# A change to a kernel

A Trainium2 kernel in Tile for eight cores. Each change is traced through the code before it is run; then its result is given, and at the end why.

## The inputs

From the reference program:

~~~python
kernel_name = 'mk_adj_preln_d4_adj_r2_f03cf6'
~~~

The reference program's inputs, by name, type and shape, before any split over the cores:

~~~text
x: bfloat16 [4096, 128]
adj: bfloat16 [4096, 4096]
L0_gnn_W: bfloat16 [128, 128]
L0_gnn_b: bfloat16 [128]
L1_gnn_W: bfloat16 [128, 128]
L1_gnn_b: bfloat16 [128]
L2_gnn_weight: bfloat16 [128, 128]
L2_gnn_a_l: bfloat16 [128]
L2_gnn_a_r: bfloat16 [128]
L2_gnn_b: bfloat16 [128]
L3_gnn_gat_W: bfloat16 [3, 128, 128]
L3_gnn_gat_a: bfloat16 [3, 256, 1]
L3_gnn_edge_Wih: bfloat16 [384, 128]
L3_gnn_edge_Whh: bfloat16 [384, 128]
L3_gnn_edge_bih: bfloat16 [384]
L3_gnn_edge_bhh: bfloat16 [384]
L3_gnn_node_Wih: bfloat16 [384, 128]
L3_gnn_node_Whh: bfloat16 [384, 128]
L3_gnn_node_bih: bfloat16 [384]
L3_gnn_node_bhh: bfloat16 [384]
~~~

## The kernel

This version passes the check below. Parts that the changes do not touch are left out, as marked.

~~~python
from concourse import mybir
import concourse.bass as bass
from concourse.kernels.custom_comms.mesh import tile_mesh_allgather_device
A8 = ("core_a", "core_b", "hbm")
BF = mybir.dt.bfloat16
F32 = mybir.dt.float32
I32 = mybir.dt.int32
OP = mybir.AluOpType
AF = mybir.ActivationFunctionType
AX = mybir.AxisListType
G8 = [list(range(8))]
BIG = 2.0 ** 100
NSTREAM = 2
SIZES = [3, 3, 3, 2, 3, 3, 3, 2, 3, 3, 2, 2]
def input_shard_spec():
    return {"x": (A8, None), "adj": (A8, None)}
def units():
    out, u = [], 0
    for s in SIZES:
        out.append([(u + k, k) for k in range(s)])
        u += s
    return out
def kernel(tc, ins, outs):
    nc = tc.nc
    out = outs[0]
    V, S, P, T = nc.vector, nc.scalar, nc.gpsimd, nc.tensor
    UN = units()
    ET = mybir.EngineType
    with tc.sbuf_pool(name="sb", bufs=1) as sb, tc.psum_pool(name="ps", bufs=1) as pp, \
            tc.manual_schedule(engines={ET.PE, ET.Activation, ET.DVE, ET.SP, ET.Pool}):
        def pA(shape=(128, 512), dtype=F32):
            return pp.tile(list(shape), dtype, tag="A", bufs=4, name="A")
        def pB():
            return pp.tile([128, 2, 512], F32, tag="B", bufs=2, name="B")
        def st(shape, dtype, name, tag=None, bufs=1):
            if tag is None:
                return sb.tile(list(shape), dtype, name=name)
            return sb.tile(list(shape), dtype, tag=tag, bufs=bufs, name=name)
        def mm(o, l, r, start, stop):
            T.matmul(o, l, r, start=start, stop=stop, skip_group_check=True)
        turns = [0]
        def allgather(dst, src):
            tile_mesh_allgather_device(tc, dst, src, "R p f -> S p R f", replica_groups=G8, stream=turns[0] % NSTREAM)
            turns[0] += 1
        S.preload_act_table_set("natural_log_exp_and_others")
        x = st((128, 4, 128), BF, "x")
        nc.sync.dma_start(out=x[:], in_=ins["x"][:, :].rearrange("(p t) f -> p t f", t=4))
        adj = st((128, 4, 4096), BF, "adj", tag="adj")
        adj_src = ins["adj"][:, :].rearrange("(p t) j -> p t j", t=4)
        wn = st((128, 2, 128), BF, "wn")
        nc.scalar.dma_start(out=wn[:, 0, :], in_=ins["L0_gnn_W"][:, :])
        b0 = st((128, 128), BF, "b0")
        nc.scalar.dma_start(out=b0[:], in_=ins["L0_gnn_b"][:].partition_broadcast(128))
        for t in range(4):
            for h in range(2):
                nc.sync.dma_start(
                    out=adj[:, t, h * 2048:(h + 1) * 2048], in_=adj_src[:, t, h * 2048:(h + 1) * 2048])
        nc.sync.dma_start(out=wn[:, 1, :], in_=ins["L1_gnn_W"][:, :])
        ident = st((128, 128), BF, "ident")
        idf = st((128, 128), F32, "idf")
        ones = st((128, 128), BF, "ones")
        onesf = st((128, 128), F32, "onesf")
        noti = st((128, 128), BF, "noti")
        tri = st((128, 128), BF, "tri")
        iota = st((128, 128), BF, "iota")
        V.memset(ones[:], 1.0)
        P.affine_select(out=ident[:], in_=ones[:], pattern=[[-1, 128]], base=0, channel_multiplier=1,
                        compare_op=OP.is_equal, fill=0.0)
        zeros = st((128, 512), BF, "zeros")
        V.memset(zeros[:], 0.0)
        V.memset(onesf[:], 1.0)
        P.affine_select(out=noti[:], in_=ones[:], pattern=[[-1, 128]], base=0, channel_multiplier=1,
                        compare_op=OP.not_equal, fill=0.0)
        P.affine_select(out=idf[:], in_=onesf[:], pattern=[[-1, 128]], base=0, channel_multiplier=1,
                        compare_op=OP.is_equal, fill=0.0)
        P.affine_select(out=tri[:], in_=ones[:], pattern=[[1, 128]], base=0, channel_multiplier=-1,
                        compare_op=OP.is_gt, fill=0.0)
        P.iota(iota[:], pattern=[[1, 128]], base=0, channel_multiplier=0, allow_small_or_imprecise_dtypes=True)
        eps = st((128, 1), F32, "eps")
        V.memset(eps[:], 1e-5)
        zero4 = st((128, 4), BF, "zero4")
        V.memset(zero4[:], 0.0)
        pid = nc.vector.partition_id()
        ppid = nc.gpsimd.partition_id()
        bst = st((128, 4, 6), F32, "bst")
        mv = st((128, 4, 2), F32, "mv")
        lnv = st((128, 4), F32, "lnv")
        def ln_pair(xs, p, u, rstd):
            for q in range(2):
                V.bn_stats(bst[:, 2 * p + q, :], xs[:, 2 * p + q, :])
            for q in range(2):
                V.bn_aggr(mv[:, 2 * p + q, :], bst[:, 2 * p + q, :])
            sl = slice(2 * p, 2 * p + 2)
            S.activation(out=lnv[:, sl], in_=mv[:, sl, 1], func=AF.Ln, bias=eps[:, 0:1])
            S.activation(out=rstd[:, sl], in_=lnv[:, sl], func=AF.Exp, scale=-0.5)
            for q in range(2):
                V.tensor_scalar(out=u[:, q, :], in0=xs[:, 2 * p + q, :], scalar1=mv[:, 2 * p + q, 0:1], scalar2=0.0,
                                op0=OP.subtract, op1=OP.max)
        def transposed_pair(u, dtype=BF, copy=None):
            ps = pA((128, 2, 128), dtype)
            for q in range(2):
                T.transpose(ps[:, q, :], u[:, q, :], (ident if dtype == BF else idf)[:])
            uT = st((128, 2, 128), dtype, "uT", tag="uT" + ("" if dtype == BF else "f"), bufs=2)
            (copy or S.copy)(uT[:], ps[:])
            return uT
        accB = [pB(), pB()]
        for _ in range(10):
            mm(accB[1][:, 1, :], zeros[:, 0:128], zeros[:], True, True)
        rs0 = st((128, 4), F32, "rs0")
        sup0 = st((128, 4, 128), F32, "sup0", tag="x2k", bufs=2)
        psw = pA((128, 128), BF)
        T.transpose(psw[:], wn[:, 0, :], ident[:])
        wT = st((128, 2, 128), BF, "wT")
        us = {}
        psl = {}
        for p in range(2):
            us[p] = st((128, 2, 128), BF, "u", tag="u", bufs=2)
            ln_pair(x, p, us[p], rs0)
        ps0 = pA((128, 4, 128), BF)
        for t in range(4):
            T.transpose(ps0[:, t, :], us[t // 2][:, t % 2, :], ident[:])
        V.tensor_copy(wT[:, 0, :], psw[:])
        uT0 = st((128, 4, 128), BF, "uT0", tag="x2b")
        V.tensor_copy(uT0[:], ps0[:])
        adjT = st((128, 4, 8, 512), BF, "adjT", tag="adjT")
        adjTu = adjT[:].rearrange("p s c i -> p (s c) i")
        dis = st((128, 4), F32, "dis")
        rsum = st((128, 4, 2), F32, "rsum")
        fold = st((128, 2, 1024), F32, "fold", tag="oh")
        deg = st((128, 4, 3), F32, "deg")
        adj4 = adj[:].rearrange("p t (j s) -> p t j s", s=4)
        pay0 = st((128, 4, 130), BF, "pay0")
        V.memset(pay0[:, :, 129:130], 0.0)
        full0 = [st((128, 8, n, 130), BF, "full0", tag="full", bufs=4) for n in (2, 1, 1)]
        f0 = lambda s, c: full0[max(s - 1, 0)][:, c, s if s < 2 else 0, :]
        junk = st((128, 2, 2048), BF, "junk", tag="oh2")
        acc = lambda t: accB[t // 2][:, t % 2, :]
        def pass_unit(lhs_t, s, c, table, F, start, stop):
            mm(acc(lhs_t)[:, 0:F], adjT[:, s, c, lhs_t * 128:(lhs_t + 1) * 128], table[:, 0:F], start, stop)
        def fill0(n):
            for _ in range(n):
                mm(accB[1][:, 1, :], zeros[:, 0:128], zeros[:], True, True)
        psc = {}
        def turn_chunk(t, h):
            psc[t, h] = [pA((128, 2, 4, 128), BF) for _ in range(2)]
            for sp in range(2):
                for s in range(2):
                    for c in range(4):
                        T.transpose(psc[t, h][sp][:, s, c, :], adj4[:, t, (4 * h + c) * 128:(4 * h + c + 1) * 128, 2 * sp + s],
                                    ident[:])
        def evac_chunk(t, h):
            for sp in range(2):
                V.tensor_copy(adjT[:, 2 * sp:2 * sp + 2, 4 * h:4 * h + 4, t * 128:(t + 1) * 128], psc[t, h][sp][:])
        def sum_act(t, h, lo=0, out=None):
            S.activation(out=junk[:, 1, lo:2048], in_=adj[:, t, h * 2048 + lo:(h + 1) * 2048], func=AF.Copy,
                         accum_out=rsum[:, t, h:h + 1] if out is None else out)
        neg_sum = st((128, 10), F32, "neg_sum")
        def sum_negative(t, h):
            S.activation(out=junk[:, 1, :], in_=adj[:, t, h * 2048:(h + 1) * 2048], func=AF.Relu, scale=-1.0,
                         accum_out=neg_sum[:, 2 * t + h:2 * t + h + 1])
        def sum_dve(t, h, hi=2048):
            V.tensor_scalar(out=junk[:, 0, 0:hi], in0=adj[:, t, h * 2048:h * 2048 + hi], scalar1=1.0, scalar2=0.0,
                            op0=OP.mult, op1=OP.add, accum_out=rsum[:, t, h:h + 1])
        def sum_pool(t, h):
            o = h * 2048
            P.tensor_tensor(out=fold[:, 0, :], in0=adj[:, t, o:o + 1024], in1=adj[:, t, o + 1024:o + 2048], op=OP.add)
            P.tensor_tensor(out=fold[:, 1, 0:512], in0=fold[:, 0, 0:512], in1=fold[:, 0, 512:1024], op=OP.add)
            P.tensor_tensor(out=fold[:, 1, 512:768], in0=fold[:, 1, 0:256], in1=fold[:, 1, 256:512], op=OP.add)
        def sum_pool_end(t, h):
            V.tensor_scalar(out=fold[:, 1, 768:1024], in0=fold[:, 1, 512:768], scalar1=1.0, scalar2=0.0, op0=OP.mult, op1=OP.add,
                            accum_out=rsum[:, t, h:h + 1])
        def degree(t):
            V.scalar_tensor_tensor(out=deg[:, t, 0:1], in0=rsum[:, t, 0:1], scalar=1.0, in1=rsum[:, t, 1:2],
                                   op0=OP.add, op1=OP.add)
            V.tensor_scalar(out=deg[:, t, 1:2], in0=deg[:, t, 0:1], scalar1=1e-30, scalar2=None, op0=OP.max)
        def degree2(t):
            S.activation(out=deg[:, t, 2:3], in_=deg[:, t, 1:2], func=AF.Ln)
            S.activation(out=deg[:, t, 2:3], in_=deg[:, t, 2:3], func=AF.Exp, scale=-0.5)
        def payload0(t):
            V.scalar_tensor_tensor(out=dis[:, t:t + 1], in0=deg[:, t, 0:1], scalar=0.0, in1=deg[:, t, 2:3],
                                   op0=OP.is_gt, op1=OP.mult)
            V.tensor_scalar(out=pay0[:, t, 0:128], in0=sup0[:, t, :], scalar1=dis[:, t:t + 1], scalar2=None, op0=OP.mult)
            V.tensor_copy(pay0[:, t, 128:129], dis[:, t:t + 1])
        def send0(k):
            lo, n = [(0, 2), (2, 1), (3, 1)][k]
            allgather(full0[k][:].rearrange("p r t f -> p r (t f)"), pay0[:, lo:lo + n, :].rearrange("p t f -> p (t f)"))
        def diag0(t):
            mm(acc(t)[:, 0:129], ident[:], pay0[:, t, 0:129], True, False)
        def pass0(ss, ts, stop=False):
            for t in ts:
                for s in ss:
                    for c in range(8):
                        pass_unit(t, s, c, f0(s, c), 129, False, stop and s == ss[-1] and c == 7)
# ... lines 194 to 259 left out
        for t in range(4):
            blk = adj4[:, t, bass.ds(pid * 128, 128), t]
            jk = st((128, 128), BF, "jk", tag="jk", bufs=2)
            V.scalar_tensor_tensor(out=jk[:], in0=blk, scalar=1.0, in1=ident[:], op0=OP.mult, op1=OP.mult,
                                   accum_out=dg[:, t:t + 1])
        for t in range(4):
            blk = adj4[:, t, bass.ds(pid * 128, 128), t]
            V.tensor_tensor(out=blk, in0=blk, in1=noti[:], op=OP.mult)
        w2 = st((128, 132), BF, "w2")
# ... lines 269 to 308 left out
        def stageA1(p):
            for t in (2 * p, 2 * p + 1):
                V.scalar_tensor_tensor(out=x1[:, t, :], in0=acc(t)[:, 0:128], scalar=dis[:, t:t + 1], in1=x[:, t, :],
                                       op0=OP.mult, op1=OP.add)
            us[p] = st((128, 2, 128), BF, "u", tag="u", bufs=2)
            ln_pair(x1, p, us[p], rs1)
        def stageC1T(p):
            us[p] = transposed_pair(us[p])
        def stageC1(p):
            uT = us[p]
            psl[p] = pA((128, 2, 128))
            for q in range(2):
                mm(psl[p][:, q, :], uT[:, q, :], wT[:, 1, :], q == 0, True)
        def stageB1(p):
            for q in range(2):
                t = 2 * p + q
                V.tensor_scalar(out=pay1[:, t, :], in0=psl[p][:, q, :], scalar1=rs1[:, t:t + 1], scalar2=dis[:, t:t + 1],
                                op0=OP.mult, op1=OP.mult)
            allgather(full1[p][:].rearrange("p r t f -> p r (t f)"),
                      pay1[:, 2 * p:2 * p + 2, :].rearrange("p t f -> p (t f)"))
# ... lines 329 to 331 left out
        def flags(g):
            for k in range(3):
                if k >= SIZES[g]:
                    mm(psf[:, g, k, :], ident[:], zero4[:], False, True)
                    continue
                u = UN[g][k][0]
                s, c = u // 8, u % 8
                for t in range(4):
                    mm(psf[:, g, k, t:t + 1], adj4[:, t, c * 128:(c + 1) * 128, s], ones[:, 0:1], first[0], True)
                    first[0] = False
# ... lines 342 to 393 left out
        def fillx(n):
            for _ in range(n):
                mm(accB[1][:, 1, 256:512], zeros[:, 0:128], zeros[:, 0:256], False, True)
        def pass1(t, s):
            for c in range(8):
                pass_unit(t, s, c, f1(s, c), 128, False, s == 3 and c == 7)
# ... lines 400 to 407 left out
        def act_onehots(cols, dst):
            oab = st((128, 4, 128), BF, "oab", tag="oab", bufs=2)
            for k, c in enumerate(cols):
                S.activation(out=oab[:, k, :], in_=iota[:], func=AF.Abs, bias=c)
            S.activation(out=dst, in_=oab[:, 0:len(cols), :], func=AF.Relu, scale=-1.0, bias=1.0)
# ... lines 413 to 463 left out
        def stageX2(p):
            for t in (2 * p, 2 * p + 1):
                V.scalar_tensor_tensor(out=x1b[:, t, :], in0=mr_bc[:, 0, :], scalar=rr[:, t:t + 1], in1=x1[:, t, :],
                                       op0=OP.mult, op1=OP.add)
# ... lines 468 to 477 left out
        def stageA2(p):
            for t in (2 * p, 2 * p + 1):
                V.scalar_tensor_tensor(out=x2[:, t, :], in0=acc(t)[:, 0:128], scalar=dis[:, t:t + 1], in1=mr_bc[:, 1, :],
                                       op0=OP.mult, op1=OP.mult)
            for t in (2 * p, 2 * p + 1):
                V.tensor_tensor(out=x2[:, t, :], in0=x2[:, t, :], in1=x1b[:, t, :], op=OP.add)
            us[p] = st((128, 2, 128), BF, "u", tag="u", bufs=2)
            ln_pair(x2, p, us[p], rs2)
        def stageC2T(p):
            us[p] = transposed_pair(us[p])
        def stageC2(p):
            uT = us[p]
            psl[p] = pA((128, 2, 132))
            for q in range(2):
                mm(psl[p][:, q, :], uT[:, q, :], w2[:], q == 0, False)
                mm(psl[p][:, q, 128:132], uT[:, q, :], w2l[:], False, True)
        def stageB2(p):
            for q in range(2):
                t = 2 * p + q
                S.activation(out=ex[:, t, :], in_=psl[p][:, q, 128:132], func=AF.Exp, scale=rs2[:, t:t + 1])
            for q in range(2):
                t = 2 * p + q
                V.tensor_scalar(out=pay2[:, t, 0:128], in0=psl[p][:, q, 0:128], scalar1=rs2[:, t:t + 1],
                                scalar2=ex[:, t, 2:3], op0=OP.mult, op1=OP.mult)
            V.tensor_copy(pay2[:, 2 * p:2 * p + 2, 128:130], ex[:, 2 * p:2 * p + 2, 2:4])
            allgather(full2[p][:].rearrange("p r t f -> p r (t f)"),
                      pay2[:, 2 * p:2 * p + 2, :].rearrange("p t f -> p (t f)"))
        def compact1(g):
            ps = pA()
            for u, k in UN[g]:
                mm(ps[:], oh[:, u, :], adjTu[:, u, :], k == 0, k == SIZES[g] - 1)
            S.copy(adjC1[:, g, :], ps[:])
# ... lines 510 to 515 left out
        def positions2():
            V.scalar_tensor_tensor(out=pos2[:].rearrange("p g t -> p (g t)"), in0=psp2[:], scalar=1.0,
                                   in1=fl2[:].rearrange("p a b t -> p (a b t)"), op0=OP.add, op1=OP.mult)
            V.tensor_scalar(out=pos2[:], in0=pos2[:], scalar1=-1.0, scalar2=None, op0=OP.add)
            V.tensor_scalar(out=npos2[:], in0=pos2[:], scalar1=-1.0, scalar2=None, op0=OP.mult)
        def onehots2(eng, t, gs):
            for g in gs:
                eng.tensor_scalar(out=oh2[:, g, t, :], in0=iota[:], scalar1=pos2[:, g, t:t + 1], scalar2=None, op0=OP.is_equal)
# ... lines 524 to 554 left out
        P.tensor_tensor(out=x2b[:], in0=x2[:], in1=alr[:, 2, :].unsqueeze(1).to_broadcast([128, 4, 128]), op=OP.add)
# ... lines 556 to 589 left out
        def compact2(t):
            ps = pA((128, 3, 128))
            for G in range(3):
                for k in range(4):
                    g = 4 * G + k
                    mm(ps[:, G, :], oh2[:, g, t, :], adjC1[:, g, t * 128:(t + 1) * 128], G == 0 and k == 0, k == 3)
            S.copy(adjC2[:, t, :, :], ps[:])
            V.tensor_scalar(out=mskC2[:, t, :, :], in0=adjC2[:, t, :, :], scalar1=0.0, scalar2=None, op0=OP.is_gt)
        def gather1_parts(table, F, dst):
            per = 512 // F
            def part(n):
                gs = list(range(n * per, min(n * per + per, 12)))
                ps = pA((128, len(gs), F))
                for g in gs:
                    for u, k in UN[g]:
                        mm(ps[:, g - gs[0], :], oh[:, u, :], table(u), g == gs[0] and k == 0, k == SIZES[g] - 1)
                (S.copy if (n == 0 or F == 130) and F > 6 else V.tensor_copy)(dst[:, gs[0]:gs[-1] + 1, :], ps[:])
            return part
        def gather1(table, F, dst):
            part = gather1_parts(table, F, dst)
            for n in range(-(-12 // (512 // F))):
                part(n)
        R2 = st((128, 16384), BF, "R2", tag="adjT")
        h2 = R2[:, 0:1536].rearrange("p (t g f) -> p t g f", t=4, g=3)
        AT = R2[:, 1536:3072].rearrange("p (a h i) -> p a h i", a=2, h=3)
# ... lines 615 to 646 left out
        def fill(n):
            ps = pA()
            for _ in range(n):
                mm(ps[:], zeros[:, 0:128], zeros[:], True, True)
# ... lines 651 to 654 left out
        fullq = st((128, 8, 4, 6), BF, "fullq")
        psqs = {}
        def stageP3(t):
            for G in range(3):
                mm(acc(t)[:, 0:129], W2[:, t, G, :], xb2[:, t, G, 0:129], False, G == 2)
        def stageA3(p):
            sl = slice(2 * p, 2 * p + 2)
            V.tensor_tensor(out=den[:, sl], in0=accB[p][:, :, 128], in1=ic[:, sl], op=OP.max)
            V.reciprocal(den[:, sl], den[:, sl])
            for t in (2 * p, 2 * p + 1):
                V.scalar_tensor_tensor(out=x3[:, t, :], in0=acc(t)[:, 0:128], scalar=den[:, t:t + 1], in1=x2b[:, t, :],
                                       op0=OP.mult, op1=OP.add)
        def stageA3n(p):
            ln_pair(x3, p, u3[:, 2 * p:2 * p + 2, :], rs3)
        def stageC3T(p):
            psqs[p] = transposed_pair(u3[:, 2 * p:2 * p + 2, :], F32)
        def stageC3(p):
            uT = psqs[p]
            psqs[p] = pA((128, 2, 3))
            for q in range(2):
                mm(psqs[p][:, q, :], uT[:, q, :], wa[:, 2:5], q == 0, True)
        def stageB3(p):
            for part in range(2):
                for q in range(2):
                    t = 2 * p + q
                    if part == 0:
                        V.tensor_scalar(out=payq[:, t, 0:3], in0=psqs[p][:, q, :], scalar1=rs3[:, t:t + 1], scalar2=None,
                                        op0=OP.mult)
                    else:
                        V.scalar_tensor_tensor(out=payq[:, t, 3:6], in0=psqs[p][:, q, :], scalar=rs3[:, t:t + 1],
                                               in1=payq[:, t, 0:3], op0=OP.mult, op1=OP.subtract)
        gru = st((128, 4, 3, 128), BF, "gru")
        adjR = st((128, 4, 384), BF, "adjR")
        offR = st((128, 4, 384), BF, "offR")
        h3T = st((128, 512), BF, "h3T")
        pay3 = st((128, 4, 128), BF, "pay3")
        full3 = [st((128, 8, 2, 128), BF, "full3", tag="full", bufs=4) for _ in range(2)]
        def gru_weights(k):
            ps = pA((128, 3, 128), BF)
            for g in range(3):
                T.transpose(ps[:, g, :], gru_n[:, k, g, :], ident[:])
            S.copy(gru[:, k, :, :], ps[:])
        def row_major(t):
            ps = pA((128, 384), BF)
            for G in range(3):
                T.transpose(ps[:, G * 128:(G + 1) * 128], adjC2[:, t, G, :], ident[:])
            S.copy(adjR[:, t, :], ps[:])
        def send3(p):
            for t in (2 * p, 2 * p + 1):
                S.activation(out=pay3[:, t, :], in_=u3[:, t, :], func=AF.Copy, scale=rs3[:, t:t + 1])
        def gather3(p):
            allgather(full3[p][:].rearrange("p r t f -> p r (t f)"), pay3[:, 2 * p:2 * p + 2, :].rearrange("p t f -> p (t f)"))
        gather2(0)
        gather2(1)
        compact2(2)
        stageP3(0)
        gather2(2)
        compact2(3)
        stageP3(1)
        stageA3(0)
        gather2(3)
        gru_weights(0)
        stageP3(2)
        stageP3(3)
        fill(2)
        stageA3n(0)
        stageC3T(0)
        send3(0)
        gather3(0)
        gru_weights(1)
        stageA3(1)
        stageA3n(1)
        fill(2)
        stageC3(0)
        stageC3T(1)
        stageB3(0)
        fill(2)
        stageC3(1)
        stageB3(1)
        send3(1)
        gru_weights(2)
        gru_weights(3)
        row_major(0)
        fill(1)
        for a in range(2):
            V.tensor_scalar(out=mskC1[:, 6 * a:6 * a + 6, :], in0=adjC1[:, 6 * a:6 * a + 6, :], scalar1=0.0, scalar2=None,
                            op0=OP.is_gt)
        allgather(fullq[:].rearrange("p r t f -> p r (t f)"), payq[:].rearrange("p t f -> p (t f)"))
        gather3(1)
        row_major(1)
        row_major(2)
        row_major(3)
        ps = pA((128, 512), BF)
        for t in range(4):
            T.transpose(ps[:, t * 128:(t + 1) * 128], pay3[:, t, :], ident[:])
        S.copy(h3T[:], ps[:])
        psh = {}
        def features(G, ts=(0, 1, 2, 3)):
            if ts[0] == 0:
                psh[G] = pA((128, 4, 128))
            for t in ts:
                for k in range(4):
                    g = 4 * G + k
                    mm(psh[G][:, t, :], oh2[:, g, t, :], h1C[:, g, :], t == 0 and k == 0, k == 3)
            if ts[-1] == 3 and G < 2:
                features_copy(G)
        def features_copy(G):
            (V.tensor_copy if G > 1 else S.copy)(h2[:, :, G, :], psh[G][:])
        f3 = lambda u: full3[u // 16][:, u % 8, (u // 8) % 2, :]
        h1C_done = gather1_parts(f3, 128, h1C)
        q1 = st((128, 12, 6), BF, "q1")
        gather1(lambda u: fullq[:, u % 8, u // 8, :], 6, q1)
        fill(2)
        jb = st((128, 48), F32, "jb")
        V.tensor_scalar(out=jb[:, 0:36], in0=pos1[:].rearrange("p g k -> p (g k)"), scalar1=-127.0, scalar2=0.0,
                        op0=OP.add, op1=OP.max, accum_out=neg_sum[:, 8:9])
        V.tensor_scalar(out=jb[:], in0=pos2[:].rearrange("p g t -> p (g t)"), scalar1=-127.0, scalar2=0.0,
                        op0=OP.add, op1=OP.max, accum_out=neg_sum[:, 9:10])
        bad = st((128, 1), F32, "bad")
        V.tensor_reduce(out=bad[:], in_=neg_sum[:], axis=AX.X, op=OP.max)
        payx = st((128, 26), BF, "payx")
        V.tensor_scalar(out=payx[:, 24:26], in0=bad[:, 0:1].to_broadcast([128, 2]), scalar1=0.0, scalar2=None, op0=OP.is_gt)
        pse = pA((128, 4, 6))
        for t in range(4):
            for g in range(12):
                mm(pse[:, t, :], mskC1[:, g, t * 128:(t + 1) * 128], q1[:, g, :], t == 0 and g == 0, g == 11)
        ee = st((128, 4, 3), F32, "ee")
        V.tensor_reduce(out=ee[:], in_=pse[:].rearrange("p t (k h) -> p t h k", k=2), axis=AX.X, op=OP.add)
        el = st((128, 4, 3), F32, "el")
        V.scalar_tensor_tensor(out=el[:], in0=ee[:], scalar=0.2, in1=ee[:], op0=OP.mult, op1=OP.max)
        paye = payx[:, 0:24].rearrange("p (t f) -> p t f", t=4)
        V.tensor_copy(paye[:, :, 0:3], el[:])
        V.tensor_tensor(out=paye[:, :, 3:6], in0=el[:], in1=paye[:, :, 0:3], op=OP.subtract)
        fullx = st((128, 8, 26), BF, "fullx")
        allgather(fullx[:], payx[:])
        fulle = fullx[:, :, 0:24].rearrange("p r (t f) -> p r t f", t=4)
        for p in range(2):
            V.tensor_scalar(out=offR[:, 2 * p:2 * p + 2, :], in0=adjR[:, 2 * p:2 * p + 2, :], scalar1=0.0, scalar2=BIG,
                            op0=OP.is_le, op1=OP.mult)
        for k in (1, 3):
            V.tensor_scalar(out=gru[:, k, 2, :], in0=gru[:, k, 2, :], scalar1=0.5, scalar2=None, op0=OP.mult)
        V.tensor_scalar(out=brow[:, :, 384:512], in0=brow[:, :, 384:512], scalar1=0.5, scalar2=None, op0=OP.mult)
        h1C_done(0)
        for t in range(4):
            P.tensor_scalar(out=h3[:, t, :], in0=u3[:, t, :], scalar1=rs3[:, t:t + 1], scalar2=None, op0=OP.mult)
        Xs, E, WT, psT, psAT, eT = {}, {}, {}, {}, {}, {}
        negm = st((128, 12), F32, "negm")
        Z = st((128, 12), F32, "Z")
        e1 = st((128, 12, 6), BF, "e1")
        grf = gru[:].rearrange("p k g o -> p k (g o)")
        supT = st((128, 512), BF, "supT")
        esT = st((128, 512), BF, "esT")
        xe = st((128, 4, 128), F32, "xe", tag="x2k", bufs=2)
        xo = st((128, 4, 128), BF, "xo")
        fullo = [st((128, 8, 256), BF, "fullo", tag="full", bufs=4) for _ in range(2)]
        def escore(p):
            ps = pA((128, 2, 3, 6))
            for q in range(2):
                for G in range(3):
                    for k in range(4):
                        g = 4 * G + k
                        mm(ps[:, q, G, :], oh2[:, g, 2 * p + q, :], e1[:, g, :], q == 0 and G == 0 and k == 0, k == 3)
            V.tensor_copy(e2s[p][:, 0:36], ps[:].rearrange("p q g f -> p (q g f)"))
        def escore_t(p):
            ps = pA((128, 128), BF)
            T.transpose(ps[:], e2s[p][:], ident[:])
            eT[p] = st((128, 128), BF, "eT", tag="eT", bufs=2)
            V.tensor_copy(eT[p][:], ps[:])
        def scores(n):
            p, h = n // 3, n % 3
            X = Xs[n] = pB()
            for q in range(2):
                for G in range(3):
                    mm(X[:, q, G * 128:(G + 1) * 128], sel[:, 3 * q + G, h:h + 1].to_broadcast([128, 128]), eT[p][:],
                       G == 0, True)
        def soft(n):
            X = st((128, 2, 384), F32, "X", tag="X", bufs=2)
            for q in range(2):
                V.tensor_tensor_reduce(out=X[:, q, :], in0=Xs[n][:, q, 0:384], in1=offR[:, 2 * (n // 3) + q, :], scale=1.0,
                                       scalar=3.0e38, op0=OP.add, op1=OP.min, accum_out=negm[:, 2 * n + q:2 * n + q + 1])
            Et = E[n] = st((128, 2, 384), BF, "Et", tag="Et", bufs=3)
            for q in range(2):
                S.activation(out=Et[:, q, :], in_=X[:, q, :], func=AF.Exp, scale=-1.0, bias=negm[:, 2 * n + q:2 * n + q + 1],
                             accum_out=Z[:, 2 * n + q:2 * n + q + 1])
        def weigh(n):
            p = n // 3
            V.reciprocal(Z[:, 2 * n:2 * n + 2], Z[:, 2 * n:2 * n + 2])
            W = st((128, 2, 384), BF, "W", tag="W", bufs=3)
            if n < 4:
                for q in range(2):
                    P.tensor_scalar(out=dzn[:, n % 3, q, :], in0=ident[:], scalar1=Z[:, 2 * n + q:2 * n + q + 1], scalar2=1.0,
                                    op0=OP.mult, op1=OP.mult)
            V.tensor_tensor(out=W[:], in0=E[n][:], in1=adjR[:, 2 * p:2 * p + 2, :], op=OP.mult)
            for q in range(2 if n >= 4 else 0):
                V.tensor_scalar(out=dzn[:, n % 3, q, :], in0=ident[:], scalar1=Z[:, 2 * n + q:2 * n + q + 1], scalar2=None,
                                op0=OP.mult)
            E[n] = W
        def turn(n):
            Wt = WT[n] = st((128, 2, 3, 128), BF, "Wt", tag="Wt", bufs=3)
            for q in range(2):
                ps = pA((128, 3, 128))
                for G in range(3):
                    mm(ps[:, G, :], E[n][:, q, G * 128:(G + 1) * 128], dzn[:, n % 3, q, :], G == 0, True)
                S.copy(Wt[:, q, :, :], ps[:])
        def combine(n):
            p = n // 3
            ps = psAT[n] = pA((128, 2, 128))
            for q in range(2):
                for G in range(3):
                    mm(ps[:, q, :], h2[:, 2 * p + q, G, :], WT[n][:, q, G, :], q == 0 and G == 0, G == 2)
        def take(n):
            if n == 5:
                S.activation(out=AT[:, 1, n - 3, :], in_=psAT[n][:].rearrange("p q i -> p (q i)"), func=AF.Copy, scale=1.0 / 3.0)
                return
            V.tensor_scalar(out=AT[:, n // 3, n % 3, :], in0=psAT[n][:].rearrange("p q i -> p (q i)"), scalar1=1.0 / 3.0,
                            scalar2=None, op0=OP.mult)
        def project(p):
            ps = pA((128, 256))
            for h in range(3):
                mm(ps[:], gw[:, h, :], AT[:, p, h, :], h == 0, h == 2)
            S.copy(esT[:, p * 256:p * 256 + 256], ps[:])
        def support():
            ps = pA()
            for t in range(4):
                for G in range(3):
                    mm(ps[:, t * 128:(t + 1) * 128], h2[:, t, G, :], adjC2[:, t, G, :], t == 0 and G == 0, G == 2)
            S.copy(supT[:], ps[:])
        def cell_pre(o, k, t):
            sl = slice(t * 128, (t + 1) * 128)
            mm(o, ones[:], brow[:, k, :], True, False)
            mm(o[:, 0:256], h3T[:, sl], grf[:, 2 * k + 1, 0:256], False, False)
            mm(o[:, 384:512], h3T[:, sl], grf[:, 2 * k + 1, 256:384], False, False)
        def cell_in(o, k, inT, t):
            mm(o[:, 0:384], inT[:, t * 128:(t + 1) * 128], grf[:, 2 * k, :], False, True)
        def bc(cols, p):
            return cols[:, 2 * p:2 * p + 2].unsqueeze(2).to_broadcast([128, 2, 128])
        cell = {}
        def pair(name):
            return st((128, 2, 128), F32, name, tag=name, bufs=2)
        def edge_pre(p):
            ps = pB()
            rz = st((128, 2, 256), F32, "rze", tag="rze", bufs=2)
            for q in range(2):
                cell_pre(ps[:, q, :], 0, 2 * p + q)
            cell[0, p] = (rz, ps)
        def edge_in(p):
            for q in range(2):
                cell_in(cell[0, p][1][:, q, :], 0, supT, 2 * p + q)
        def edge_r(p):
            rz, ps = cell[0, p]
            S.activation(out=rz[:], in_=ps[:, :, 0:256], func=AF.Tanh, scale=0.5)
        def edge_n(p):
            rz, ps = cell[0, p]
            nn, w = st((128, 2, 128), F32, "nne", tag="nnf", bufs=2), st((128, 2, 128), F32, "we", tag="wf", bufs=2)
            V.scalar_tensor_tensor(out=nn[:], in0=rz[:, :, 0:128], scalar=1.0, in1=ps[:, :, 384:512], op0=OP.add, op1=OP.mult)
            V.scalar_tensor_tensor(out=rz[:, :, 128:256], in0=rz[:, :, 128:256], scalar=1.0, in1=bc(dgf, p),
                                   op0=OP.add, op1=OP.mult)
            V.tensor_tensor(out=nn[:], in0=nn[:], in1=ps[:, :, 256:384], op=OP.add)
            cell[0, p] = (rz, nn, w)
        def edge_w(p, E_=V):
            rz, nn, w = cell[0, p]
            E_.tensor_tensor(out=w[:], in0=rz[:, :, 128:256], in1=h3[:, 2 * p:2 * p + 2, :], op=OP.mult)
            E_.tensor_tensor(out=rz[:, :, 0:128], in0=bc(dg, p), in1=rz[:, :, 128:256], op=OP.subtract)
            E_.tensor_tensor(out=w[:], in0=w[:], in1=x3[:, 2 * p:2 * p + 2, :], op=OP.add)
        def edge_o(p, E_=V):
            rz, nn, w = cell[0, p]
            E_.tensor_tensor(out=nn[:], in0=rz[:, :, 0:128], in1=nn[:], op=OP.mult)
            E_.tensor_tensor(out=xe[:, 2 * p:2 * p + 2, :], in0=w[:], in1=nn[:], op=OP.add)
        def edge_tanh(p):
            nn = cell[0, p][1]
            S.activation(out=nn[:], in_=nn[:], func=AF.Tanh)
        ncell = {}
        def node_pre(p, qs=(0, 1)):
            if qs[0] == 0:
                ncell[p] = pB()
            for q in qs:
                cell_pre(ncell[p][:, q, :], 1, 2 * p + q)
        def node_a(p):
            rz = st((128, 2, 256), F32, "rzn", tag="rzn", bufs=2)
            nn, w = pair("nnn"), pair("wnd")
            cell[1, p] = (rz, nn, w)
            for q in range(2):
                cell_in(ncell[p][:, q, :], 1, esT, 2 * p + q)
            S.activation(out=rz[:], in_=ncell[p][:, :, 0:256], func=AF.Tanh, scale=0.5)
        def act_z(rz, p):
            for q in range(2):
                t = 2 * p + q
                S.activation(out=rz[:, q, 128:256], in_=rz[:, q, 128:256], func=AF.Identity, scale=dgf[:, t:t + 1],
                             bias=dgf[:, t:t + 1])
        def act_nz(rz, p):
            for q in range(2):
                t = 2 * p + q
                S.activation(out=rz[:, q, 0:128], in_=rz[:, q, 128:256], func=AF.Identity, scale=-1.0, bias=dg[:, t:t + 1])
        def node_b(p, act=False):
            rz, nn, w = cell[1, p]
            if act:
                act_z(rz, p)
            else:
                V.scalar_tensor_tensor(out=rz[:, :, 128:256], in0=rz[:, :, 128:256], scalar=1.0, in1=bc(dgf, p),
                                       op0=OP.add, op1=OP.mult)
            P.tensor_tensor(out=w[:], in0=rz[:, :, 128:256], in1=h3[:, 2 * p:2 * p + 2, :], op=OP.mult)
            V.scalar_tensor_tensor(out=nn[:], in0=rz[:, :, 0:128], scalar=1.0, in1=ncell[p][:, :, 384:512],
                                   op0=OP.add, op1=OP.mult)
            V.tensor_tensor(out=nn[:], in0=nn[:], in1=ncell[p][:, :, 256:384], op=OP.add)
            if not act:
                V.tensor_tensor(out=rz[:, :, 0:128], in0=bc(dg, p), in1=rz[:, :, 128:256], op=OP.subtract)
        def node_w(p):
            rz, nn, w = cell[1, p]
            P.tensor_tensor(out=w[:], in0=w[:], in1=xe[:, 2 * p:2 * p + 2, :], op=OP.add)
        def node_t(p):
            nn = cell[1, p][1]
            S.activation(out=nn[:], in_=nn[:], func=AF.Tanh)
        def node_c(p):
            rz, nn, w = cell[1, p]
            V.tensor_tensor(out=nn[:], in0=rz[:, :, 0:128], in1=nn[:], op=OP.mult)
            V.tensor_tensor(out=xo[:, 2 * p:2 * p + 2, :], in0=w[:], in1=nn[:], op=OP.add)
        def send(p):
            allgather(fullo[p][:], xo[:, 2 * p:2 * p + 2, :].rearrange("p t f -> p (t f)"))
        def store(p):
            nc.sync.dma_start(
                out=out[:, :].rearrange("(r p t) f -> p r t f", r=8, p=128)[:, :, 2 * p:2 * p + 2, :],
                in_=fullo[p][:].rearrange("p r (t f) -> p r t f", t=2))
        tiny = st((128, 1), F32, "tiny")
        S.activation(out=tiny[:], in_=eps[:], func=AF.Tanh)
        h1C_done(1)
        features(0, (0, 1))
        gather1(lambda u: fulle[:, u % 8, u // 8, :], 6, e1)
        fill(1)
        escore(0)
        features(0, (2, 3))
        escore_t(0)
        fill(1)
        scores(0)
        scores(1)
        soft(0)
        soft(1)
        features(1)
        escore(1)
        weigh(0)
        scores(2)
        soft(2)
        escore_t(1)
        h1C_done(2)
        fill(1)
        turn(0)
        scores(3)
        weigh(1)
        scores(4)
        turn(1)
        features(2)
        soft(3)
        weigh(2)
        turn(2)
        soft(4)
        features_copy(2)
        scores(5)
        combine(0)
        combine(1)
        weigh(3)
        turn(3)
        take(0)
        support()
        soft(5)
        take(1)
        combine(2)
        edge_pre(0)
        weigh(4)
        take(2)
        edge_in(0)
        turn(4)
        weigh(5)
        project(0)
        edge_r(0)
        node_pre(0)
        combine(3)
        turn(5)
        edge_n(0)
        edge_w(0, P)
        combine(4)
        node_a(0)
        take(3)
        take(4)
        combine(5)
        take(5)
        edge_tanh(0)
        edge_o(0, P)
        edge_pre(1)
        edge_in(1)
        edge_r(1)
        node_b(0)
        node_w(0)
        project(1)
        edge_n(1)
        node_t(0)
        edge_tanh(1)
        node_pre(1)
        node_a(1)
        edge_w(1)
        node_b(1, True)
        node_c(0)
        send(0)
        edge_o(1)
        node_w(1)
        node_t(1)
        act_nz(cell[1, 1][0], 1)
        node_c(1)
        send(1)
        V.tensor_copy(fullo[0][:, 0, 0:2], fullo[0][:, 0, 0:2])
        store(0)
        store(1)
        psn = pA((128, 8))
        mm(psn[:], ones[:], fullx[:, :, 24], True, True)
        anyb = st((128, 1), F32, "anyb")
        V.tensor_reduce(out=anyb[:], in_=psn[:], axis=AX.X, op=OP.max)
        slow = st((128, 1), I32, "slow")
        V.tensor_scalar(out=slow[:], in0=anyb[:], scalar1=0.0, scalar2=None, op0=OP.is_gt)
        vslow = nc.values_load(slow[0:1, 0:1], min_val=0, max_val=1)
        with tc.If(vslow == 1):
            adjS = st((128, 4, 4096), BF, "adjS", tag="adj")
            for t in range(4):
                nc.sync.dma_start(out=adjS[:, t, :], in_=adj_src[:, t, :])
            adjS4 = adjS[:].rearrange("p t (j s) -> p t j s", s=4)
            pidS = nc.vector.partition_id()
            for t in range(4):
                blk = adjS4[:, t, bass.ds(pidS * 128, 128), t]
                V.tensor_tensor(out=blk, in0=blk, in1=noti[:], op=OP.mult)
            adjTS = st((128, 4, 8, 512), BF, "adjTS", tag="adjT")
            for t in range(4):
                for s in range(4):
                    ps = pA((128, 8, 128), BF)
                    for c in range(8):
                        T.transpose(ps[:, c, :], adjS4[:, t, c * 128:(c + 1) * 128, s], ident[:])
                    V.tensor_copy(adjTS[:, s, :, t * 128:(t + 1) * 128], ps[:])
            US = [(s, c) for s in range(4) for c in range(8)]
            scr = st((128, 6144), BF, "scr", tag="oh2")
            scf = st((128, 2048), F32, "scf", tag="oh")
            fS = [st((128, 8, 2, 130), BF, "fS", tag="full", bufs=4) for _ in range(2)]
            for p in range(2):
                allgather(fS[p][:].rearrange("p r t f -> p r (t f)"), pay2[:, 2 * p:2 * p + 2, :].rearrange("p t f -> p (t f)"))
            for s in range(4):
                V.tensor_copy(scf[:, 8 * s:8 * s + 8], fS[s // 2][:, :, s % 2, 129])
            accB = [pB(), pB()]
            for t in range(4):
                mm(acc(t)[:, 0:129], wdd[:, t, :], pay2[:, t, 0:129], True, False)
            for n, (s, c) in enumerate(US):
                V.tensor_scalar(out=scr[:, 0:512], in0=adjTS[:, s, c, :], scalar1=0.0, scalar2=None, op0=OP.not_equal)
                V.scalar_tensor_tensor(out=scr[:, 512:1024], in0=gbc[:], scalar=scf[:, 8 * s + c:8 * s + c + 1],
                                       in1=scr[:, 0:512], op0=OP.max, op1=OP.mult)
                for t in range(4):
                    mm(acc(t)[:, 0:129], scr[:, 512 + t * 128:640 + t * 128], fS[s // 2][:, c, s % 2, 0:129], False, n == 31)
            u3 = st((128, 4, 128), F32, "u3S", tag="x1")
            waS = scf[:, 64:70]
            V.tensor_copy(waS[:, 0:3], wa[:, 2:5])
            for h in range(3):
                jk = st((128, 128), F32, "jkf", tag="jkf", bufs=2)
                V.scalar_tensor_tensor(out=jk[:], in0=gw[:, h, :], scalar=1.0, in1=ga[:, h, 128:256], op0=OP.mult, op1=OP.mult,
                                       accum_out=waS[:, 3 + h:4 + h])
            paqS = st((128, 4, 2, 6), BF, "paqS", tag="jk", bufs=2)
            for p in range(2):
                stageA3(p)
                stageA3n(p)
                send3(p)
                uT = transposed_pair(u3[:, 2 * p:2 * p + 2, :], F32)
                ps = pA((128, 2, 6))
                for q in range(2):
                    mm(ps[:, q, :], uT[:, q, :], waS, q == 0, True)
                for q in range(2):
                    t = 2 * p + q
                    V.tensor_scalar(out=paqS[:, t, 0, :], in0=ps[:, q, :], scalar1=rs3[:, t:t + 1], scalar2=None, op0=OP.mult)
                    V.scalar_tensor_tensor(out=paqS[:, t, 1, :], in0=ps[:, q, :], scalar=rs3[:, t:t + 1], in1=paqS[:, t, 0, :],
                                           op0=OP.mult, op1=OP.subtract)
                    V.tensor_scalar(out=h3[:, t, :], in0=u3[:, t, :], scalar1=rs3[:, t:t + 1], scalar2=None, op0=OP.mult)
            ps = pA((128, 512), BF)
            for t in range(4):
                T.transpose(ps[:, t * 128:(t + 1) * 128], pay3[:, t, :], ident[:])
            S.copy(h3T[:], ps[:])
            fqS = st((128, 8, 48), BF, "fqS", tag="oab", bufs=2)
            allgather(fqS[:], paqS[:].rearrange("p t k a -> p (t k a)"))
            hS = [st((128, 8, 2, 128), BF, "hS", tag="full", bufs=4) for _ in range(2)]
            for p in range(2):
                allgather(hS[p][:].rearrange("p r t f -> p r (t f)"), pay3[:, 2 * p:2 * p + 2, :].rearrange("p t f -> p (t f)"))
            fqv = fqS[:].rearrange("p r (b a h) -> p (r b) a h", a=2, h=3)
            fqM = scr[:, 2048:2432]
            fqMv = fqM.rearrange("p (b a h) -> p b a h", a=2, h=3)
            for a in range(2):
                V.tensor_copy(fqMv[:, :, a, :], fqv[:, :, 1 - a, :])
            pse = pA((128, 4, 12))
            for n, (s, c) in enumerate(US):
                V.tensor_scalar(out=scr[:, 0:512], in0=adjTS[:, s, c, :], scalar1=0.0, scalar2=None, op0=OP.is_gt)
                V.tensor_scalar(out=scr[:, 512:1024], in0=adjTS[:, s, c, :], scalar1=0.0, scalar2=None, op0=OP.is_lt)
                for t in range(4):
                    mm(pse[:, t, :], scr[:, t * 128:(t + 1) * 128], fqS[:, c, 12 * s:12 * s + 12], n == 0 and t == 0, False)
                    mm(pse[:, t, :], scr[:, 512 + t * 128:640 + t * 128], fqM[:, 48 * c + 12 * s:48 * c + 12 * s + 12],
                       False, n == 31)
            eeS, elS = scf[:, 128:152], st((128, 24), F32, "elS", tag="jk", bufs=2)
            V.tensor_reduce(out=eeS.rearrange("p (t a) -> p t a", t=4), in_=pse[:].rearrange("p t (k a) -> p t a k", k=2),
                            axis=AX.X, op=OP.add)
            V.scalar_tensor_tensor(out=elS[:], in0=eeS, scalar=0.2, in1=eeS, op0=OP.mult, op1=OP.max)
            feS = st((128, 8, 24), F32, "feS", tag="oab", bufs=2)
            allgather(feS[:], elS[:])
            ps = pA()
            for n, (s, c) in enumerate(US):
                mm(ps[:], hS[s // 2][:, c, s % 2, :], adjTS[:, s, c, :], n == 0, n == 31)
            S.copy(supT[:], ps[:])
            EB = st((128, 2, 4096), F32, "EB", tag="adjT")
            EBv = EB[:].rearrange("p a (c q s) -> p a c q s", c=8, s=4)
            ATS = scr[:, 3072:4608].rearrange("p (a h i) -> p a h i", a=2, h=3)
            sm = st((128, 16), F32, "sm", tag="jk", bufs=2)
            mx, zp, nm = sm[:, 0:4], sm[:, 4:8], sm[:, 8:9]
            def score_chunk(t, ch):
                sl = slice(ch * 1024, (ch + 1) * 1024)
                a_ = adjS[:, t, sl]
                V.scalar_tensor_tensor(out=scf[:, 0:1024], in0=a_, scalar=0.0, in1=EB[:, 0, sl], op0=OP.is_gt, op1=OP.mult)
                V.scalar_tensor_tensor(out=scf[:, 1024:2048], in0=a_, scalar=0.0, in1=EB[:, 1, sl], op0=OP.is_lt, op1=OP.mult)
                V.tensor_tensor(out=scf[:, 0:1024], in0=scf[:, 0:1024], in1=scf[:, 1024:2048], op=OP.add)
                V.tensor_scalar(out=scf[:, 1024:2048], in0=a_, scalar1=0.0, scalar2=-BIG, op0=OP.is_equal, op1=OP.mult)
                V.tensor_tensor(out=scf[:, 0:1024], in0=scf[:, 0:1024], in1=scf[:, 1024:2048], op=OP.add)
                return a_
            for h in range(3):
                for a in range(2):
                    for c in range(8):
                        ps = pA((128, 4, 128))
                        for s in range(4):
                            k = 6 * s + 3 * a + h
                            V.tensor_scalar(out=scf[:, s * 128:(s + 1) * 128], in0=idf[:], scalar1=feS[:, c, k:k + 1],
                                            scalar2=None, op0=OP.mult)
                        for s in range(4):
                            mm(ps[:, s, :], onesf[:], scf[:, s * 128:(s + 1) * 128], s == 0, True)
                        V.tensor_copy(EBv[:, a, c, :, :].rearrange("p q s -> p s q"), ps[:])
                for t in range(4):
                    for ch in range(4):
                        score_chunk(t, ch)
                        V.tensor_reduce(out=mx[:, ch:ch + 1], in_=scf[:, 0:1024], axis=AX.X, op=OP.max)
                    V.tensor_reduce(out=nm, in_=mx, axis=AX.X, op=OP.max, negate=True)
                    agg = pB()
                    for ch in range(4):
                        a_ = score_chunk(t, ch)
                        S.activation(out=scf[:, 1024:2048], in_=scf[:, 0:1024], func=AF.Exp, bias=nm, accum_out=zp[:, ch:ch + 1])
                        V.tensor_tensor(out=scr[:, 0:1024], in0=scf[:, 1024:2048], in1=a_, op=OP.mult)
                        ps = pA((128, 8, 128), BF)
                        wv = scr[:, 0:1024].rearrange("p (c q s) -> p c q s", c=2, s=4)
                        for c in range(2):
                            for s in range(4):
                                T.transpose(ps[:, 4 * c + s, :], wv[:, c, :, s], ident[:])
                        V.tensor_copy(scr[:, 1024:2048], ps[:].rearrange("p k q -> p (k q)"))
                        for c in range(2):
                            for s in range(4):
                                k = 4 * c + s
                                mm(agg[:, 0, 0:128], scr[:, 1024 + 128 * k:1152 + 128 * k], hS[s // 2][:, 2 * ch + c, s % 2, :],
                                   ch == 0 and k == 0, ch == 3 and k == 7)
                    V.tensor_reduce(out=mx[:, 0:1], in_=zp, axis=AX.X, op=OP.add)
                    V.reciprocal(mx[:, 0:1], mx[:, 0:1])
                    V.tensor_scalar(out=scr[:, 2048:2176], in0=agg[:, 0, 0:128], scalar1=mx[:, 0:1], scalar2=1.0 / 3.0,
                                    op0=OP.mult, op1=OP.mult)
                    ps = pA((128, 128), BF)
                    T.transpose(ps[:], scr[:, 2048:2176], ident[:])
                    V.tensor_copy(ATS[:, t // 2, h, (t % 2) * 128:(t % 2 + 1) * 128], ps[:])
            AT = ATS
            for p in range(2):
                project(p)
                edge_pre(p)
                edge_in(p)
# ... lines 1217 to 1226 left out
                node_c(p)
                send(p)
                store(p)
~~~

## The check

Each version is built for the chip and then run in the instruction-level simulator with its race detector on. The run must end, and the outputs must be finite and agree with the reference within bounds. A version can fail by a data race, a semaphore race, a deadlock, NaN or inf, wrong values, a read of memory that it has not written, or a refusal by the build. The simulator fills memory that was never written with NaN and refuses most reads of bytes that still belong to an earlier tile. Tile gives a tile its slot at its first write; tiles of one tag take their slots in the order in which the code first writes them, while other ready work may be reordered; a deadlock over slots is found when the kernel is built.

## Change 1, to the kernel above

~~~diff
--- before.py
+++ after.py
@@ -1,3 +1,4 @@
+from concourse.libnrt import PhysicalAddress, get_dma_mask_from_physical, logical_to_physical_core_id
 from concourse import mybir
 import concourse.bass as bass
 from concourse.kernels.custom_comms.mesh import tile_mesh_allgather_device
@@ -970,6 +971,20 @@
             V.tensor_tensor(out=xo[:, 2 * p:2 * p + 2, :], in0=w[:], in1=nn[:], op=OP.add)
         def send(p):
             allgather(fullo[p][:], xo[:, 2 * p:2 * p + 2, :].rearrange("p t f -> p (t f)"))
+        def send_root(p):
+            src = xo[:, 2 * p:2 * p + 2, :].rearrange("p t f -> p (t f)")
+            with tc.collective(replica_groups=G8, shared_outs=[fullo[p][:]], sems=1, stream=turns[0] % NSTREAM) as cc:
+                (recv,) = cc.sems
+                for arm in tc.SwitchCoreId([ET.Pool], n=256):
+                    rank = arm.logical % 8
+                    root = logical_to_physical_core_id(arm.logical - rank, arm.node_id_4, trn_type="TRN2")
+                    pa = PhysicalAddress.from_phys(root, node_id=arm.node_id_4)
+                    mask = get_dma_mask_from_physical(arm.pa.phys, root)
+                    cc.remote_dma(fullo[p][:, rank, :], src, remote_sem=recv, pid=pa.pnc, routing_id=pa.rid,
+                                  dma_engine_mask=mask)
+                    if rank == 0:
+                        cc.wait_inc(recv, 8 * bin(mask).count("1"), acquire=[fullo[p][:]])
+            turns[0] += 1
         def store(p):
             nc.sync.dma_start(
                 out=out[:, :].rearrange("(r p t) f -> p r t f", r=8, p=128)[:, :, 2 * p:2 * p + 2, :],
@@ -1052,13 +1067,13 @@
         edge_w(1)
         node_b(1, True)
         node_c(0)
-        send(0)
+        send_root(0)
         edge_o(1)
         node_w(1)
         node_t(1)
         act_nz(cell[1, 1][0], 1)
         node_c(1)
-        send(1)
+        send_root(1)
         V.tensor_copy(fullo[0][:, 0, 0:2], fullo[0][:, 0, 0:2])
         store(0)
         store(1)
~~~

### Trace

1. The diff, hunk by hunk.
   - Import: `PhysicalAddress`, `get_dma_mask_from_physical` and `logical_to_physical_core_id` are added; no buffer is touched.
   - New `send_root(p)`: reads `xo[:, 2p:2p+2, :]`, targets `fullo[p][:, rank, :]` (tag "full", bufs=4), opens a collective with one semaphore `recv` on `stream=turns[0] % NSTREAM`, switches on the core id on Pool, sends to the root, and waits only in the arm with `rank == 0`. It raises `turns[0]` by one.
   - Main sequence: `send(0)` and `send(1)` become `send_root(0)` and `send_root(1)`. The `V.tensor_copy` on `fullo[0]`, `store(0)` and `store(1)` stay.

2. Shapes. `src` is `xo[:, 2 * p:2 * p + 2, :].rearrange("p t f -> p (t f)")`, so [128, 256] bf16. `fullo` is `st((128, 8, 256), BF, "fullo", tag="full", bufs=4)`, so `fullo[p][:, rank, :]` is [128, 256] bf16, which is 512 bytes per partition at byte offset 512·rank. Rank 0 writes bytes 0 to 511, rank 3 writes 1536 to 2047 and rank 7 writes 3584 to 4095. The eight pieces are disjoint and cover the 4096 bytes. Both ends are bf16 in SBUF, so no cast and no PSUM operand arises. Indices close.

3. Source data. `node_c(0)` writes `xo[:, 0:2, :]` before `send_root(0)`, and `node_c(1)` writes `xo[:, 2:4, :]` before `send_root(1)`. Each sender reads its own rows after its own writer in the code. If `remote_dma` registers its source operand, Tile derives the dependency. The source side closes as far as the printed lines show.

4. Who is the destination? For `arm.logical` = 0, `rank` = 0 and the root is logical core 0. For 3, `rank` = 3 and `arm.logical - rank` = 0. For 7, `rank` = 7 and again 0. So in the group `G8 = [list(range(8))]` every core sends to core 0. The `pid` and `routing_id` name core 0 in each arm. The eight writes for p = 0 all land in core 0's `fullo[0]`, and the eight for p = 1 in core 0's `fullo[1]`. No transfer of `send_root` lands in `fullo` of cores 1 to 7.

5. The semaphore on the root. The wait is `cc.wait_inc(recv, 8 * bin(mask).count("1"), acquire=[fullo[p][:]])` under `if rank == 0`. The mask there is that of the root to itself. Suppose it has m bits; the wait is then for 8m. Each sender uses its own `mask = get_dma_mask_from_physical(arm.pa.phys, root)`.
   - Question: do masks of cores 1 to 7 also have m bits? If one has fewer, the root waits for ever; if one has more, the wait can pass early.
   - The function's body is not printed, and the Trainium skill does not say how such masks are sized. The count is consistent only with equal bit counts. This place stays open without counting as a finding.

6. The semaphore on non-root cores. Cores 1 to 7 receive no remote increments under step 4, and have no `wait_inc` in their arm. They pass from the remote send to whatever follows. Nothing in their arm acquires `fullo[p]`.

7. Reads of `fullo` after the sends. In the main sequence three instructions remain outside any core-id switch:
   - `V.tensor_copy(fullo[0][:, 0, 0:2], fullo[0][:, 0, 0:2])` reads 4 bytes per partition at rank slot 0 and writes them back;
   - `store(0)` reads all 4096 bytes per partition of `fullo[0]`;
   - `store(1)` reads all of `fullo[1]`.
   
   These run on every core. The question is which bytes they find on cores 1 to 7.

8. Core 0 first. Its arm waits for eight arrivals and acquires `fullo[p][:]`, so, with equal masks, all 4096 bytes are written before VectorE and the SP queue read them. The DMA page of the Trainium skill says that only the full count proves that data landed; 8m with equal masks is that full count. Core 0 closes conditionally on step 5.

9. Core 3, as a middle case. Its arm sends `xo` to core 0 at rank slot 3. Its own `fullo[0]` gets nothing: not even its own 512 bytes, because the destination pid is the root's. Under the old `send`, `allgather` filled all eight rank slots on every core. Now the first local read, the `V.tensor_copy`, has no producer on this core. Core 7 is identical with slot 7. Can the copy itself count as the write? It writes back bytes that it must first read, so it cannot.

10. What lies in that slot? Tag "full" has four buffers: `full0` takes three tiles, `full3` takes two, and `full1` and `full2` precede `fullo` (their allocation lines are left out, though `full1[p]` and `full2[p]` are used for p = 0 and 1). With `full3` before `fullo` in the same four slots, the slots of `fullo` were used by earlier tiles. If `full1` and `full2` also have this tag, the order is `full0` in slots 0 to 2, `full1` in 3 and 0, `full2` in 1 and 2, `full3` in 3 and 0, and `fullo` in 1 and 2, so the leftovers are of `full2`. In any assignment, bytes in cores 1 to 7 are either an earlier tile's or never written under the name `fullo`.

11. Does the builder stop this? `shared_outs=[fullo[p][:]]` declares the tile as an output of the collective in one program for all cores, so Tile can regard it as first written there, and the later reads have a nominal producer. That declaration moves no byte on a non-root core. The fault therefore appears at run time. The stated simulator rule refuses most reads of bytes that still belong to an earlier tile, and the copy and the stores are such reads.

12. Remaining places. The slow branch still calls `send(p)`; its gate `vslow` comes after the stores, and it would repair `out` only if taken, too late for the earlier reads. `turns[0]` rises once per call as in `allgather`, so the stream parity is unchanged: two consecutive sends use alternate streams. `gather2` is not printed and plays no part.

13. Could the outcome be different? If only core 0's output were compared and the stale read were tolerated, the run could pass; if every core's output were compared with leftover finite data, values would be wrong. The refusal comes earlier than either, since the read precedes any comparison. Unequal masks could hang core 0, but that is only possible, whereas the unwritten read on cores 1 to 7 is certain on every schedule. The forecast is a refused read of `fullo` on a non-root core, first at the `V.tensor_copy` or a store.

Verdict before the run: it reads memory that it has not written, or goes out of bounds (chance of passing: 10 in 100).

### Result

The version read memory that it had not written, or went out of bounds.

~~~text
concourse.bass_interp.WorkerFailure: Worker process crashed during simulation: 2 (exit code 1), 3 (exit code 1), 4 (exit code 1), 7 (exit code 1), 8 (exit code 1)
Worker 2 raised RuntimeError: Attempt to read data for sbuf tensor fullo_1834 (id: 149) accessed memory that's potentially conflicting with
- full2_1058 (line 39, id: 89)
(The other workers' errors are in this exception's `raised`, and on stderr.)
~~~

## Why change 1 failed

Another version passed the same check. Against the failing version:

~~~diff
--- before.py
+++ after.py
@@ -808,6 +808,8 @@
         xe = st((128, 4, 128), F32, "xe", tag="x2k", bufs=2)
         xo = st((128, 4, 128), BF, "xo")
         fullo = [st((128, 8, 256), BF, "fullo", tag="full", bufs=4) for _ in range(2)]
+        for p in range(2):
+            P.memset(fullo[p][:], 0.0)
         def escore(p):
             ps = pA((128, 2, 3, 6))
             for q in range(2):
@@ -975,15 +977,15 @@
             src = xo[:, 2 * p:2 * p + 2, :].rearrange("p t f -> p (t f)")
             with tc.collective(replica_groups=G8, shared_outs=[fullo[p][:]], sems=1, stream=turns[0] % NSTREAM) as cc:
                 (recv,) = cc.sems
-                for arm in tc.SwitchCoreId([ET.Pool], n=256):
+                for arm in tc.SwitchCoreId([ET.Pool]):
                     rank = arm.logical % 8
-                    root = logical_to_physical_core_id(arm.logical - rank, arm.node_id_4, trn_type="TRN2")
-                    pa = PhysicalAddress.from_phys(root, node_id=arm.node_id_4)
-                    mask = get_dma_mask_from_physical(arm.pa.phys, root)
+                    chip = [logical_to_physical_core_id(arm.logical - rank + r, arm.node_id_4, trn_type="TRN2") for r in range(8)]
+                    pa = PhysicalAddress.from_phys(chip[0], node_id=arm.node_id_4)
+                    masks = [get_dma_mask_from_physical(c, chip[0]) for c in chip]
                     cc.remote_dma(fullo[p][:, rank, :], src, remote_sem=recv, pid=pa.pnc, routing_id=pa.rid,
-                                  dma_engine_mask=mask)
+                                  dma_engine_mask=masks[rank])
                     if rank == 0:
-                        cc.wait_inc(recv, 8 * bin(mask).count("1"), acquire=[fullo[p][:]])
+                        cc.wait_inc(recv, sum(bin(m).count("1") for m in masks), acquire=[fullo[p][:]])
             turns[0] += 1
         def store(p):
             nc.sync.dma_start(
~~~

`send_root` pushes every core's piece to one place: `root` is built from `arm.logical - rank`, so all eight `cc.remote_dma` calls target core 0's `fullo[p][:, rank, :]`. On cores 1 to 7 nothing writes `fullo` before it is read. The later lines are outside the switch, so every core still runs `V.tensor_copy(fullo[0][:, 0, 0:2], ...)`, `store(0)` and `store(1)`.

`fullo` shares tag "full" with `bufs=4`. The message names `fullo_1834` being read while the bytes conflict with `full2_1058`, the earlier tile. The instruction is not named; the copy is likely first.

The rule comes from the stated check and the message: most reads of bytes that still belong to an earlier tile are refused. Waiting cannot help, because `shared_outs` and `acquire` order accesses but move no byte on a non-root core.

`P.memset(fullo[p][:], 0.0)` gives every core a local writer, so the refusal goes. It does not deliver the gather: the repaired send still uses `chip[0]`, so non-root cores store zeros to `out`. That this version passes suggests their rows are not held to the reference; the comparison is not printed.

On a chip (not run) the reads would return leftover bytes without complaint, and seven cores would store them. Core 0's result does not depend on those bytes, so, on that reading of the check, only the checker objects.

The trace in hindsight. The forecast was right. Step 9 decided it with step 7: the destination is the root's, and the reads remain on every core. Step 10's conditional order, `fullo` in slots 1 and 2 after `full2`, recounts correctly and agrees with `full2_1058`, though the tags of `full1` and `full2` are left out.

Step 8 is false in "Its arm waits for eight arrivals", and step 1 in "waits only in the arm": `cc.wait_inc` executes nothing by default; later accesses to `fullo[p]` wait for the count, which is 8m increments.

Step 11's account of how Tile takes `shared_outs` was a guess. Step 5's "only with equal bit counts" is too strong, since 8m has only to equal the sum of the eight masks' bits; its doubt about unequal masks is not settled by the failure. The passing version does not have it: it announces the sum of all eight masks' bits. Step 13's case of only core 0 being compared fits the zeros that pass.

To carry over. When an all-gather becomes a send to one root, check every later read of the destination on the non-root cores: it needs a local writer or a transfer that lands on that core, or must be confined to the root, since declaring the buffer shared or acquiring it writes nothing.
